# A change to a kernel

A Trainium2 kernel in raw Bass. Each change is traced through the code before it is run; then its result is given, and at the end why.

## The inputs

From the reference program:

~~~python
kernel_name = 'mk_cond_resid_d1_seqx_r2_bb4d94'
~~~

The reference program's inputs, by name, type and shape:

~~~text
x: float32 [64, 128, 512]
fside_16xSxS_0: float32 [16, 128, 128]
cond_64: float32 [64, 64]
mask_BxS_bk0: bool [64, 128]
L0_cond_g_in: float32 [512]
L0_cond_null_attn_bias: float32 [16]
L0_cond_Wq: float32 [512, 1024]
L0_cond_Wkv: float32 [512, 128]
L0_cond_Wo: float32 [1024, 512]
L0_cond_g_out: float32 [512]
~~~

## The kernel

This version passes the check below. Parts that the changes do not touch are left out, as marked.

~~~python
from contextlib import ExitStack
import concourse.bass as bass
from concourse import mybir
F32 = mybir.dt.float32
F32R = mybir.dt.float32r
U8 = mybir.dt.uint8
ALU = mybir.AluOpType
ACT = mybir.ActivationFunctionType
P = 128
B, N, DIM = 64, 128, 512
H, DH = 16, 64
INNER = H * DH
EPS = 1e-5
SCALE = DH ** -0.5
MASKED = 1e38
KT = DIM // P
WP = 4
KX = 2
XT = KT // KX
BY_PE = 2
OT = INNER // P
GB = 2
TOK = GB * N
GROUPS = B // GB
HC = 4
HALF = N // 2
BLK = 32
BOT, TOP = 2 * N, 2 * HALF
WIDE = N + HALF
CB = H // HC
CG = GB * CB
PAIRS = GROUPS // 2
CP = 2 * CG
QT = INNER // P
WBLOCKS = (BOT + TOP) // BLK
PLAN = {"pv": 6, "heads": 6, "out": 7, "stats": 8, "norm": 8, "add": 10}
PLAN_63 = PLAN | {"add": 8}
TAIL = 5
LAG_T = 2
FRONT = {
    0: [("q", 6, 0), ("q", 7, 0)],
    1: [("kv", 0, 1)],
    2: [("q", 0, 1)],
    4: [("q", 1, 1), ("q", 2, 1)],
# ... lines 45 to 59 stand in the diff
    [(1, 0), (1, 1), (1, 2), (1, 3), (0, 0), (0, 1)],
)
def attention_block(nc, x, attn_bias, null_kv, mask, g_in, null_bias, wq, wkv, wo, g_out, out):
    x_pairs = x.rearrange("(q r) p d -> q p r d", r=2 * GB)
    out_pairs = out.rearrange("(q r) p d -> q p r d", r=2 * GB)
    mask_pairs = mask.rearrange("(q r) n -> q (r n)", r=2 * GB)
    with ExitStack() as ctx:
        def sb(name, shape, dt=F32):
            return ctx.enter_context(nc.sbuf_tensor(name, shape, dt))
        def psum(name, shape):
            return ctx.enter_context(nc.psum_tensor(name, shape, F32))
        def sem(name):
            return ctx.enter_context(nc.semaphore(name))
        small = sb("small", [P, 64])
        columns = iter(range(64))
        def cols(width, rows=P):
            first = [next(columns) for _ in range(width)][0]
            return small[0:rows, first:first + width]
        ident = sb("ident", [P, P])
# ... lines 79 to 82 left out
        bias_c = sb("bias_c", [P, CB, BOT + TOP])
        nb_row = sb("nb_row", [P, CB, 2])
        gin_col = cols(KT)
        gout_row = sb("gout_row", [P, DIM])
        nk_col = cols(1, rows=DH)
        k_shift = cols(1, rows=DH)
# ... lines 89 to 94 stand in the diff
        mask_u8 = sb("mask_u8", [P, 2, GB, N], U8)
        mask_add = sb("mask_add", [P, 2, GB, N])
        x_stats = sb("x_stats", [P, GB, 6])
        x_mv = sb("x_mv", [P, GB, 2])
        x_var = cols(GB)
        x_rstd = cols(GB)
# ... lines 101 to 110 left out
        q_sb = sb("q_sb", [P, 2, CB, 2, TOK])
# ... lines 112 to 128 left out
        ps_s = [psum(f"ps_s{e}", [P, 512]) for e in range(2)]
# ... lines 130 to 132 left out
        ld_cols, ld_rows = sem("ld_cols"), sem("ld_rows")
        ld_wkv = sem("ld_wkv")
        ld_gout = sem("ld_gout")
        ld_wq, ld_wo = [sem(f"ld_wq{i}") for i in range(WP)], [sem(f"ld_wo{i}") for i in range(WP)]
        ld_bias = sem("ld_bias")
        ld_x = [sem(f"ld_x{i}") for i in range(2)]
        ld_split = sem("ld_split")
        ld_v = sem("ld_v")
        ld_res = [sem(f"ld_res{i}") for i in range(2)]
# ... lines 142 to 147 stand in the diff
        wq_hi_made, wq_lo_made, wo_hi_made = sem("wq_hi_made"), sem("wq_lo_made"), sem("wo_hi_made")
        wo_lo_by_dve, wo_lo_by_pool = sem("wo_lo_by_dve"), sem("wo_lo_by_pool")
        shifts_made = sem("shifts_made")
        bias_shifted, bias_made = sem("bias_shifted"), sem("bias_made")
        mask_made = sem("mask_made")
        x_stat_made, x_mv_made, x_var_made = sem("x_stat_made"), sem("x_mv_made"), sem("x_var_made")
        x_rstd_made, x_mr_made, x_shift_made = sem("x_rstd_made"), sem("x_mr_made"), sem("x_shift_made")
        xn_made = sem("xn_made")
        x_turned_made = sem("x_turned_made")
        proj_done = sem("proj_done")
        xt_hi_made, xt_lo_made = sem("xt_hi_made"), sem("xt_lo_made")
        k_made, v_raw_made, v_made = sem("k_made"), sem("v_raw_made"), sem("v_made")
        q_made = sem("q_made")
        s_done, s_read = sem("s_done"), sem("s_read")
        bias_b_made = sem("bias_b_made")
        exp_made, inv_made, nrm_made = sem("exp_made"), sem("inv_made"), sem("nrm_made")
        wt_made = sem("wt_made")
        pv_done, o_hi_made, o_lo_made = sem("pv_done"), sem("o_hi_made"), sem("o_lo_made")
        o_done = sem("o_done")
        y_stat_made, y_mv_made, y_var_made, y_rstd_made, y_shift_made = (
            sem("y_stat_made"), sem("y_mv_made"), sem("y_var_made"), sem("y_rstd_made"), sem("y_shift_made"))
        y_nrm_made, y_g_made, y_out_made = sem("y_nrm_made"), sem("y_g_made"), sem("y_out_made")
        COL_LOADS, ROW_LOADS, BIAS_LOADS, V_LOADS = 4, 2, 8, 8
        SPLITS = (N // BLK) * (P // BLK)
        wkv_raw = y_nrm[:, 0]
        def wq_piece(w, i):
            return w[:, :, INNER // WP * i:INNER // WP * (i + 1)]
        def wo_piece(w, i):
            return w[:, OT // WP * i:OT // WP * (i + 1)]
        def raw_piece(i, k):
            return w_raw[:, i].rearrange("p (k n) -> p k n", k=k)
        def wait(eng, s, value):
            if isinstance(value, int) and value <= 0:
                return
            eng.wait_ge(s, value)
# ... lines 183 to 193 left out
            body(PAIRS - 2, False, False, False)
            body(PAIRS - 1, False, False, True)
        def three_ahead(p, t, loads, last):
            if t // CG and loads:
                yield 2 * p + 4, p + 2, 0
            elif not (t // CG or last):
# ... lines 200 to 207 stand in the diff
            for back in range(-3, 4):
                plan = PLAN_63 if last and back == 3 else PLAN
                if 4 * back + plan[what] == t and not (first and back < 0):
                    yield 2 * GB * p + back, back
        def of_tile(ps):
            return ps[:, 0:2 * N].rearrange("p (c l q) -> p c l q", c=CB, l=2)
        def place_of(o, g):
            return o[:, g // 2].rearrange("p c (l h q) -> p c l h q", l=2, h=2)[:, :, :, g % 2]
        def bank_of(slot, kind, i):
            return ps_proj[(slot + (i if kind == "x" else USE[kind, i])) % 2]
        def proj_count(f, kind, i):
            before = USES * f + XT * (min(f, BY_PE - 1) + 1 if isinstance(f, int) else BY_PE)
            return before - XT + i + 1 if kind == "x" else before + USE[kind, i] + 1
        def halves_of(f, slot, i, from_pe):
            k = slice(KX * i, KX * (i + 1))
            if from_pe:
                turned = bank_of(slot, "x", i)[:]
            else:
                turned = x_turned[:, k].rearrange("p k n -> p (k n)")
            return turned, *(xt[:, slot, k].rearrange("p k n -> p (k n)") for xt in (xt_hi, xt_lo))
# ... lines 228 to 235 stand in the diff
        block = ctx.enter_context(nc.Block())
        @block.sync
        def _(sp):
            def load_x(q, k):
                sp.dma_start(x_in[:, k], x_pairs[q, :, GB * k:GB * (k + 1), :]).then_inc(ld_x[k], 16)
            def load_mask(q, k):
                sp.dma_start(mask_u8[:, k].rearrange("p b n -> p (b n)"),
                             mask_pairs[q, TOK * k:TOK * (k + 1)].partition_broadcast(P)).then_inc(ld_mask[k], 16)
            def load_x_and_mask(q, k):
                sp.wait_ge(xn_made, GB * (2 * q + k - 1))
                apart(sp)
                sp.wait_ge(mask_made, 2 * q + k - 1)
                apart(sp)
                load_x(q, k)
                load_mask(q, k)
            def load_res(q, i):
                sp.dma_start(x_res[:, i % GB], x_pairs[q, :, i, :]).then_inc(ld_res[i % GB], 16)
            def split_x(f):
                wait(sp, xn_made, GB * (f + 1))
                apart(sp)
                wait(sp, x_turned_made, f - BY_PE)
# ... lines 257 to 261 left out
            def spread_v(f):
                wait(sp, v_raw_made, f + 1)
                apart(sp)
                wait(sp, v_made, f)
                apart(sp)
                for a in range(2):
                    for i in range(P // BLK):
                        sp.dma_start(v_rep[BLK * i:BLK * (i + 1), a],
                                     v_raw[DH + BLK * a:DH + BLK * (a + 1)]).then_inc(ld_v, 16)
            def store(p, back, reload):
                b = back % GB
                sp.wait_ge(y_out_made, 2 * GB * p + back + 1)
                apart(sp)
                sp.dma_start(out_pairs[p + back // (2 * GB), :, back % (2 * GB), :], y_out[:, b]).then_inc(stored[b], 16)
                if reload:
                    load_res(p + (back + 2) // (2 * GB), (back + 2) % (2 * GB))
            for b in range(GB):
                sp.sem_inc(stored[b], 16)
# ... lines 280 to 314 stand in the diff
                if first:
                    split_x(BY_PE)
                else:
                    store(p, -2, True)
                spread_v(2 * p + 1)
                if not last:
# ... lines 321 to 339 left out
            for b in range(GB):
                sp.wait_ge(stored[b], 16 * GROUPS + 16)
        @block.tensor
        def _(pe):
            def scores(p, t):
                m, slot, b = CP // 2 * p + t // 2, t // CG, t // CB % GB
                wait(pe, s_read, 4 * m)
                if t // CB % GB == 0:
                    wait(pe, q_made, QT * (2 * p + t // CG) + HC // 2 * (t % CB) + 4)
                    if t % CB == 0:
                        wait(pe, k_made, 2 * (2 * p + t // CG) + 2)
# ... lines 351 to 363 left out
            def values(p, batch, back):
                slot, b = back // GB % 2, back % GB
                wait(pe, wt_made, CB * batch + CB)
# ... lines 367 to 384 left out
            def project_out(batch):
                todo = [(o, w, 2 * c + u) for u in range(2) for c in range(CB)
                        for o, w in ((o_hi, wo_hi), (o_hi, wo_lo), (o_lo, wo_hi))]
                for j, (o, w, i) in enumerate(todo):
                    if j % (len(todo) // 2) == 0:
                        wait(pe, o_lo_made, 4 * batch + 2 + 2 * (i % 2))
                    mm = pe.matmul(ps_o[:], o[:, i % 2, i // 2], w[:, i], start=(j == 0), stop=(j == len(todo) - 1))
                mm.then_inc(o_done, 1)
# ... lines 393 to 397 left out
            def front(f, slot, kind, i):
                ps = bank_of(slot, kind, i)
                by_pe = isinstance(f, int) and f < BY_PE
                if kind == "x":
                    wait(pe, q_made, QT * f - XT + i + 1)
                    if i == 0:
                        wait(pe, xn_made, GB * (f + 1))
                    for j in range(KX * GB):
# ... lines 406 to 411 stand in the diff
                    mm = project(ps, slot, wkv_hi, wkv_lo, slice(0, 2 * DH))
                else:
                    if i == 0 and not by_pe:
                        wait(pe, q_made, QT * f)
                    elif i == 1:
                        wait(pe, v_raw_made, f + 1)
                    elif i > 1:
                        wait(pe, q_made, QT * f + i - 1)
                    if isinstance(f, int) and f == 0:
# ... lines 421 to 442 stand in the diff
        @block.vector
        def _(dve):
            def logits(n, t):
                s = t % 2
                wait(dve, bias_b_made, n + 1)
                wait(dve, s_done, 2 * (n - s) + 4)
                wait(dve, exp_made, n - 1)
                apart(dve)
                for i, (bias, out_) in enumerate(zip(bot_top(bias_b[:, s]), (logit_bot[:, s], logit_top[:, s]))):
                    keys_ = bias.shape[2]
# ... lines 453 to 458 left out
            def inverse(n, t):
                s = t % 2
                wait(dve, exp_made, n + 1)
                wait(dve, nrm_made, n - 1)
                nc.vector.reciprocal(w_inv[:, s], w_sum[:, s]).then_inc(inv_made, 1)
            def transposed(n, batch, t):
                s, c, par = t % 2, t % CB, t // CB % 2
                wait(dve, nrm_made, n + 1)
                if c == 0:
                    wait(dve, pv_done, 8 * (batch - 1))
                nc.vector.transpose(wt[:, par, :, c], w_nrm[:, s]).then_inc(wt_made, 1)
            def heads_lo(batch, g):
                wait(dve, o_hi_made, 4 * batch + g + 1)
                wait(dve, o_done, batch)
                nc.vector.scalar_tensor_tensor(out=place_of(o_lo, g), in0=of_tile(ps_pv[g]), scalar=nv_col[:, 0:1],
                                               in1=place_of(o_hi, g).bitcast(F32), op0=ALU.add,
                                               op1=ALU.subtract).then_inc(o_lo_made, 1)
# ... lines 476 to 485 left out
            def x_stats_of(q, k):
                f = 2 * q + k
                wait(dve, ld_x[k], 16 * q + 16)
                for b in range(GB):
                    wait(dve, x_mv_made, GB * f + b - 1)
                    nc.vector.bn_stats(x_stats[:, b], x_in[:, k, b]).then_inc(x_stat_made, 1)
            def x_mean_var_of(f):
                wait(dve, x_shift_made, f)
                for b in range(GB):
                    wait(dve, x_stat_made, GB * f + b + 1)
                    apart(dve)
                    nc.vector.bn_aggr(x_mv[:, b], x_stats[:, b]).then_inc(x_mv_made, 1)
            def turned(f):
                wait(dve, ld_split, 16 * SPLITS * (f - BY_PE + 1))
                wait(dve, xt_lo_made, XT * f)
                nc.vector.transpose(x_turned[:].rearrange("p k (a j) -> p a k j", j=BLK),
                                    x_split[:].rearrange("p b a (k i) -> p (b a) k i", i=BLK)).then_inc(x_turned_made, 1)
            def x_low(f, slot, i, from_pe):
                x_raw, hi, lo = halves_of(f, slot, i, from_pe)
                wait(dve, xt_hi_made, XT * f + i + 1)
                nc.vector.tensor_tensor(lo, x_raw, hi.bitcast(F32), ALU.subtract).then_inc(xt_lo_made, 1)
            def mask_of(f, k):
                wait(dve, ld_mask[k], 8 * (f - k) + 16)
                wait(dve, bias_b_made, CG * (f - 1))
                nc.vector.tensor_scalar(mask_add[:, k], mask_u8[:, k], MASKED, -MASKED, ALU.mult,
                                        ALU.add).then_inc(mask_made, 1)
            def spread_v_of(f, slot):
                wait(dve, ld_v, 16 * V_LOADS * (f + 1))
                wait(dve, pv_done, 8 * (2 * f - 2))
                nc.vector.transpose(v32[:, slot].rearrange("p b j (a d) -> p a (b j) d", a=2),
                                    v_rep[:].rearrange("p a (j k) -> p a j k", k=BLK)).then_inc(v_made, 1)
            def front(f, slot, kind, i):
                if kind == "x":
                    x_low(f, slot, i, True)
                elif kind == "q":
                    wait(dve, proj_done, proj_count(f, kind, i))
                    nc.vector.tensor_copy(q_sb[:, slot, i // 2, i % 2], bank_of(slot, kind, i)[:, 0:TOK]).then_inc(q_made, 1)
# ... lines 523 to 526 left out
            nc.vector.memset(logit_top[:, :, :, HALF:HALF + 1], 0.0).then_inc(filled, 1)
            x_stats_of(0, 0)
            x_mean_var_of(0)
            dve.wait_ge(ld_cols, 16 * COL_LOADS)
            dve.wait_ge(wkv_hi_made, KT)
            for k in range(KT):
                nc.vector.scalar_tensor_tensor(
                    out=wkv_lo[:, k], in0=wkv_raw[:, 2 * DH * k:2 * DH * (k + 1)], scalar=gin_col[:, k:k + 1],
                    in1=wkv_hi[:, k].bitcast(F32), op0=ALU.mult, op1=ALU.subtract).then_inc(wkv_lo_made, 1)
            nc.vector.tensor_scalar(k_shift[:], nk_col[:], -SCALE, None, ALU.mult).then_inc(shifts_made, 1)
            nc.vector.tensor_scalar(v_shift[:], nv_col[:], -1.0, None, ALU.mult).then_inc(shifts_made, 1)
            mask_of(0, 0)
            def wq_low(i):
                dve.wait_ge(wq_hi_made, KT * (i + 1))
                for k in range(KT):
                    nc.vector.scalar_tensor_tensor(
                        out=wq_piece(wq_lo, i)[:, k], in0=raw_piece(i, KT)[:, k], scalar=gin_col[:, k:k + 1],
                        in1=wq_piece(wq_hi, i)[:, k].bitcast(F32), op0=ALU.mult,
                        op1=ALU.subtract).then_inc(wq_lo_made, 1)
            def wo_low(i):
# ... lines 547 to 577 stand in the diff
                        early = parts[:1] if not list(due("heads", p, t, first, last)) else []
                        if t < CP:
                            logits(n, t)
                        for done in due("stats", p, t, first, last):
                            out_stats(*done)
                        for part in early:
# ... lines 584 to 596 left out
                            front(*part)
                        for lag in (LAG_T, LAG_T - 1):
                            if live(t, LAG_T, first, last):
                                transposed(n - lag, 2 * GB * p + (t - LAG_T) // CB, (t - lag) % CP)
                        if t < CP:
                            inverse(n, t)
# ... lines 603 to 618 stand in the diff
                                x_mean_var_of(f)
                        if t % CG == STEP_V:
                            spread_v_of(2 * p + t // CG, t // CG)
                        if t % 2 and t % CG != STEP_HEADS - 1:
                            inverse(n, t)
                        if t % CG == STEP_XL and not last:
# ... lines 625 to 628 left out
        def _(act):
            def exponentials(n, t, late):
# ... lines 631 to 642 left out
            def heads_hi(batch, g):
                wait(act, pv_done, 8 * batch + 8)
                wait(act, o_done, batch)
                nc.scalar.activation(place_of(o_hi, g), of_tile(ps_pv[g]), ACT.Identity,
                                     bias=nv_col[:, 0:1]).then_inc(o_hi_made, 1)
# ... lines 648 to 652 left out
            def x_norm(f, slot):
                wait(act, x_shift_made, f + 1)
                if isinstance(f, int) and 0 < f <= BY_PE:
                    wait(act, proj_done, proj_count(f - 1, "x", XT - 1))
                if not (isinstance(f, int) and f <= BY_PE):
                    wait(act, ld_split, 16 * SPLITS * (f - BY_PE))
# ... lines 659 to 665 left out
            def x_high(f, slot, i, from_pe):
                x_raw, hi, lo = halves_of(f, slot, i, from_pe)
                if from_pe:
                    wait(act, proj_done, proj_count(f, "x", i))
                else:
                    wait(act, x_turned_made, f - BY_PE + 1)
                    wait(act, proj_done, proj_count(f - 2, "q", QT - 1))
                nc.scalar.copy(hi, x_raw).then_inc(xt_hi_made, 1)
            def front(f, slot, kind, i):
                if kind == "x":
                    x_high(f, slot, i, True)
                elif kind == "kv":
                    ps = bank_of(slot, kind, i)
                    wait(act, proj_done, proj_count(f, kind, i))
                    for half in range(2):
                        nc.scalar.activation(keys[DH * half:DH * (half + 1), slot].rearrange("p b n -> p (b n)"),
                                             ps[0:DH, 0:TOK], ACT.Identity,
                                             bias=k_shift[:, 0:1], scale=SCALE).then_inc(k_made, 1)
# ... lines 684 to 697 stand in the diff
                for k in range(KT):
                    nc.scalar.activation(wq_piece(wq_hi, i)[:, k], raw_piece(i, KT)[:, k], ACT.Copy,
                                         scale=gin_col[:, k:k + 1]).then_inc(wq_hi_made, 1)
# ... lines 701 to 728 stand in the diff
                        for g in range(4):
                            heads_hi(batch, g)
                    if t < CP and t % CG == STEP_HEADS:
                        exponentials(n, t, 1)
                    if t < CP:
                        exponentials(n, t, 0)
                    for done in due("norm", p, t, first, last):
# ... lines 736 to 744 stand in the diff
                        for f, q, k in three_ahead(p, t, loads, last):
                            x_norm(f, k)
            run_pairs_ahead(act, body)
        @block.gpsimd
        def _(pool):
            def masked_bias(n, g, t):
                slot, b, c, s = t // CG % 2, t // CB % GB, t % CB, t % 2
                if t % CG == 0:
                    wait(pool, mask_made, g + 1)
                wait(pool, s_read, 2 * (n - 1))
                for out_, bias in zip(bot_top(bias_b[:, s]), bot_top(bias_c[:, c])):
                    keys_ = out_.shape[2]
                    key_mask = mask_add[:, slot, b, 0:keys_].unsqueeze(1).to_broadcast([P, 2, keys_])
                    ins = nc.gpsimd.tensor_tensor(out_, bias, key_mask, ALU.add)
                ins.then_inc(bias_b_made, 1)
            def normalize(n, t):
                s = t % 2
                wait(pool, inv_made, n + 1)
                wait(pool, wt_made, n - 1)
                for i, (out_, w_exp) in enumerate(zip(bot_top(w_nrm[:, s]), (exp_bot, exp_top))):
                    keys_ = out_.shape[2]
                    ins = nc.gpsimd.tensor_tensor(out_, w_exp[:, s, :, 0:keys_],
                                                  w_inv[:, s, 2 * i:2 * i + 2].unsqueeze(2).to_broadcast([P, 2, keys_]),
                                                  ALU.mult)
                ins.then_inc(nrm_made, 1)
            def x_rstd_of(f):
                wait(pool, x_mv_made, GB * (f + 1))
                wait(pool, x_rstd_made, f)
                nc.gpsimd.tensor_tensor(x_var[:], x_mv[:, :, 1], eps_col[:], ALU.add).then_inc(x_var_made, 1)
# ... lines 774 to 777 left out
                wait(pool, x_shift_made, f)
                nc.gpsimd.tensor_tensor(x_mr[:], x_mv[:, :, 0], x_rstd[:], ALU.mult).then_inc(x_mr_made, 1)
                wait(pool, x_mr_made, f + 1)
                nc.gpsimd.tensor_tensor(x_shift[:], x_mr[:], minus_one[:], ALU.mult).then_inc(x_shift_made, 1)
            def y_scale(batch, back):
# ... lines 783 to 785 left out
                nc.gpsimd.tensor_tensor(y_var[:, c], y_mv[:, b, 1:2], eps_col[:, 0:1], ALU.add).then_inc(y_var_made, 1)
# ... lines 787 to 792 left out
            def residual(batch, back):
                b = back % GB
                wait(pool, y_nrm_made, batch + 1)
                nc.gpsimd.tensor_tensor(y_nrm[:, b], y_nrm[:, b], gout_row[:], ALU.mult).then_inc(y_g_made, 1)
                wait(pool, y_g_made, batch + 1)
                wait(pool, ld_res[b], stored_before(batch, b) + 16)
                wait(pool, stored[b], stored_before(batch, b) + 16)
                nc.gpsimd.tensor_tensor(y_out[:, b], y_nrm[:, b], x_res[:, b], ALU.add).then_inc(y_out_made, 1)
            def stored_before(batch, b):
                return 8 * (batch - b)
            nc.gpsimd.memset(ident[:], 0.0).then_inc(ident_zero, 1)
# ... lines 804 to 838 stand in the diff
                    if t % 2 == 0 and t < CP - 2 * last:
                        for ahead in range(2, 4):
                            masked_bias(n + ahead, 2 * p + (t + ahead) // CG, (t + ahead) % CP)
                    if t % CG == STEP_STATS and t < CP:
                        for f, q, k in three_ahead(p, t, loads, last):
                            x_rstd_of(f)
                    if t < CP:
                        normalize(n, t)
                    if first and t == PLAN["add"]:
# ... lines 848 to 855 stand in the diff
def kernel(**inputs):
    import numpy as _np
    import concourse.bacc as _bacc
    from concourse import mybir as _mybir
    from concourse.bass_utils import run_bass_kernel_spmd as _run
    nc = _bacc.Bacc("TRN2", target_bir_lowering=False, num_devices=1)
# ... lines 862 to 870 left out
~~~

## The check

Each version is built for the chip and then run in the instruction-level simulator with its race detector on. The run must end, and the outputs must be finite and agree with the reference within bounds. A version can fail by a data race, a semaphore race, a deadlock, NaN or inf, wrong values, a read of memory that it has not written, or a refusal by the build. The simulator fills memory that was never written with NaN and refuses most reads of bytes that still belong to an earlier tile. The race detector takes semaphore waits and drains, with what follows from them, as order. Queue order serves between TensorE's matmuls and transposes, except in the row-tile case below; on another engine it does not order a compute instruction's write after an earlier compute instruction's read, whatever the distance. It also counts as data races, when nothing orders them, two engines on one PSUM bank and 32-partition quadrant, reads included; two matmuls from different row tiles of one tiling mode into one bank and quadrant; and two Pool instructions in which different Q7 cores both read or both write the same 16 partitions, the cores being counted from each operand's start partition. A wait on an engine's compute instruction covers its earlier compute instructions. Most reads of SBUF or PSUM bytes last written under another tensor's name are refused, padding included.

## Change 1, to the kernel above

~~~diff
--- before.py
+++ after.py
@@ -45,15 +45,10 @@
     5: [("q", 3, 1), ("q", 4, 1)],
     6: [("q", 5, 1)],
 }
-FRONT_FIRST = FRONT | {
-    0: [("q", 4, 0), ("q", 5, 0)],
-    1: [("q", 6, 0), ("q", 7, 0), ("x", 0, 1), ("x", 1, 1)],
-    2: [("kv", 0, 1), ("q", 0, 1)],
-}
 PARTS = [("kv", 0)] + [("q", i) for i in range(QT)]
 USE = {part: j for j, part in enumerate(PARTS)}
 USES = len(PARTS)
-PROLOGUE = [("x", 0), ("x", 1)] + PARTS[:USE["q", 4]]
+WARM = 30
 STEP_HEADS, STEP_KV, STEP_STATS, STEP_TURN, STEP_XH, STEP_V, STEP_XN, STEP_XL, STEP_MASK = 2, 2, 3, 3, 3, 3, 5, 7, 7
 ITEMS = (
     [(1, 0), (1, 1), (1, 2), (0, 0)],
@@ -89,6 +84,7 @@
         nv_col = cols(1)
         v_shift = cols(1)
         minus_one = cols(2)
+        causal = sb("causal", [P, HALF])
         eps_col = cols(2)
         pow_col = cols(2)
         x_in = sb("x_in", [P, 2, GB, DIM])
@@ -142,6 +138,7 @@
         ld_mask = [sem(f"ld_mask{i}") for i in range(2)]
         stored = [sem(f"stored{i}") for i in range(2)]
         ident_zero, ident_made = sem("ident_zero"), sem("ident_made")
+        causal_zero, causal_made = sem("causal_zero"), sem("causal_made")
         filled = sem("filled")
         waits_taken = sem("waits_taken")
         wkv_hi_made, wkv_lo_made = sem("wkv_hi_made"), sem("wkv_lo_made")
@@ -200,8 +197,8 @@
                 yield 2 * p + 3, p + 1, 1
         def bot_top(row):
             return row[:, 0:BOT].rearrange("p (e n) -> p e n", e=2), row[:, BOT:].rearrange("p (e n) -> p e n", e=2)
-        def steps(last):
-            return range(CP + (TAIL if last else 0))
+        def steps(first, last):
+            return range(CG if first else 0, CP + (TAIL if last else 0))
         def live(t, lag, first, last):
             return not (first and t < lag) and t - lag < CP
         def due(what, p, t, first, last):
@@ -228,8 +225,7 @@
         def front_parts(p, t, first, last):
             if t >= CP:
                 return
-            table = FRONT_FIRST if first and t < CG else FRONT
-            for kind, i, ahead in table.get(t % CG, ()):
+            for kind, i, ahead in FRONT.get(t % CG, ()):
                 if last and t // CG + ahead == 2:
                     continue
                 yield 2 * p + t // CG + ahead, (t // CG + ahead) % 2, kind, i
@@ -280,35 +276,30 @@
             load_x(0, 0)
             sp.dma_start(wkv_raw.rearrange("p (k n) -> p k n", k=KT),
                          wkv.rearrange("(k p) n -> p k n", p=P)).then_inc(ld_wkv, 16)
-            sp.dma_start(gin_col[:], g_in.rearrange("(k p) -> p k", p=P),
-                         allow_slow_non_contiguous=True).then_inc(ld_cols, 16)
-            sp.dma_start(nk_col[:], null_kv[0].rearrange("(d o) -> d o", o=1)).then_inc(ld_cols, 16)
-            for half in range(2):
-                sp.dma_start(nv_col[DH * half:DH * (half + 1)],
-                             null_kv[1].rearrange("(d o) -> d o", o=1)).then_inc(ld_cols, 16)
-            load_mask(0, 0)
-            null_by_head = null_bias.rearrange("(c u e) -> u c e", u=2, e=2)
+            for i in range(WP):
+                sp.dma_start(raw_piece(i, KT), wq_piece(wq.rearrange("(k p) n -> p k n", p=P), i)).then_inc(ld_wq[i], 16)
             by_head = attn_bias.rearrange("(c u e) i j -> u e i c j", u=2, e=2)
             for u in range(2):
                 up = slice(HALF * u, HALF * (u + 1))
-                sp.dma_start(nb_row[up], null_by_head[u].partition_broadcast(HALF),
-                             allow_slow_non_contiguous=True).then_inc(ld_rows, 16)
                 for e in range(2):
                     sp.dma_start(bias_c[up, :, N * e:N * (e + 1)], by_head[u, e, HALF:N]).then_inc(ld_bias, 16)
                     sp.dma_start(bias_c[up, :, BOT + HALF * e:BOT + HALF * (e + 1)],
                                  by_head[u, e, 0:HALF, :, 0:HALF]).then_inc(ld_bias, 16)
             load_x(0, 1)
             load_mask(0, 1)
-            sp.dma_start(gout_row[:], g_out.partition_broadcast(P)).then_inc(ld_gout, 16)
-            for i in range(WP):
+            def load_wo(i):
                 sp.wait_ge(wq_lo_made, KT * (i + 1))
                 sp.dma_start(raw_piece(i, OT // WP),
                              wo_piece(wo.rearrange("(k p) n -> p k n", p=P), i)).then_inc(ld_wo[i], 16)
-                if i == 1:
-                    spread_v(0)
+            load_wo(0)
+            load_x_and_mask(1, 0)
+            load_wo(1)
+            spread_v(0)
+            load_wo(2)
+            load_wo(3)
             for i in range(GB):
                 load_res(0, i)
-            load_x_and_mask(1, 0)
+            sp.dma_start(gout_row[:], g_out.partition_broadcast(P)).then_inc(ld_gout, 16)
             def body(p, first, loads, last):
                 if not last:
                     load_x_and_mask(p + 1, 1)
@@ -406,6 +397,8 @@
                         k, b = KX * i + j // GB, j % GB
                         mm = pe.transpose(ps[:, N * j:N * (j + 1)], xn[:, b, P * k:P * (k + 1)], ident[:])
                 elif kind == "kv":
+                    if isinstance(f, int) and f == 0:
+                        pe.wait_ge(wkv_lo_made, KT)
                     if not by_pe:
                         wait(pe, q_made, QT * f - 1)
                     wait(pe, xt_lo_made, XT * (f + 1))
@@ -421,22 +414,44 @@
                         wait(pe, wq_lo_made, KT * (i * WP // QT + 1))
                     mm = project(ps, slot, wq_hi, wq_lo, slice(P * i, P * (i + 1)))
                 mm.then_inc(proj_done, 1)
-            pe.wait_ge(ident_made, 1)
-            for kind, i in PROLOGUE:
-                if kind == "kv":
-                    pe.wait_ge(wkv_lo_made, KT)
-                front(0, 0, kind, i)
+            def first_group():
+                pe.wait_ge(ident_made, 1)
+                for _ in range(WARM):
+                    pe.transpose(ps_s[0][:, 0:P], ident[:], ident[:])
+                for i in range(XT):
+                    front(0, 0, "x", i)
+                front(0, 0, "kv", 0)
+                for i in range(4):
+                    front(0, 0, "q", i)
+                scores(0, 0)
+                for i in range(4, QT):
+                    front(0, 0, "q", i)
+                scores(0, 2)
+                for i in range(XT):
+                    front(1, 1, "x", i)
+                front(1, 1, "kv", 0)
+                front(1, 1, "q", 0)
+                scores(0, 4)
+                front(1, 1, "q", 1)
+                front(1, 1, "q", 2)
+                scores(0, 6)
+                front(1, 1, "q", 3)
+                front(1, 1, "q", 4)
+                values(0, 0, 0)
+                front(1, 1, "q", 5)
+                pe.wait_ge(wo_lo_by_dve, WP // 2)
+                pe.wait_ge(wo_lo_by_pool, WP // 2)
+                project_out(0)
             def body(p, first, last):
-                for t in steps(last):
+                if first:
+                    first_group()
+                for t in steps(first, last):
                     if t % 2 == 0 and t < CP:
                         scores(p, t)
                     for batch, back in due("pv", p, t, first, last):
                         values(p, batch, back)
                     for f, slot, kind, i in front_parts(p, t, first, last):
                         front(f, slot, kind, i)
-                    if first and t == PLAN["out"]:
-                        pe.wait_ge(wo_lo_by_dve, WP // 2)
-                        pe.wait_ge(wo_lo_by_pool, WP // 2)
                     for batch, back in due("out", p, t, first, last):
                         project_out(batch)
             run_pairs(pe, body)
@@ -547,31 +562,69 @@
                 dve.wait_ge(wo_hi_made, i + 1)
                 nc.vector.tensor_tensor(wo_piece(wo_lo, i), raw_piece(i, OT // WP), wo_piece(wo_hi, i).bitcast(F32),
                                         ALU.subtract).then_inc(wo_lo_by_dve, 1)
-            def shift_bias():
-                dve.wait_ge(ld_rows, 16 * ROW_LOADS)
-                dve.wait_ge(ld_bias, 16 * BIAS_LOADS)
-                for cols_, keys_ in ((slice(0, BOT), N), (slice(BOT, BOT + TOP), HALF)):
-                    part = bias_c[:, :, cols_].rearrange("p c (e n) -> p c e n", e=2)
-                    nc.vector.tensor_tensor(part, part, nb_row[:].unsqueeze(3).to_broadcast([P, CB, 2, keys_]),
-                                            ALU.subtract).then_inc(bias_shifted, 1)
-            between = {
-                ("x", 1): lambda: (wq_low(0), wq_low(1)),
-                ("q", 0): lambda: shift_bias(),
-                ("q", 1): lambda: (x_stats_of(0, 1), x_mean_var_of(1), wq_low(2)),
-                ("q", 2): lambda: wq_low(3),
-            }
-            first_extras = {
-                1: lambda: mask_of(1, 1),
-                2: lambda: (x_stats_of(1, 0), x_mean_var_of(BY_PE)),
-                4: lambda: wo_low(2),
-                5: lambda: wo_low(3),
-            }
-            for part in PROLOGUE:
-                front(0, 0, *part)
-                if part in between:
-                    between[part]()
+            def first_group():
+                def q_copies(f, *tiles):
+                    for i in tiles:
+                        front(f, f, "q", i)
+                def turn(t):
+                    for s in range(2):
+                        transposed(t + s, t // CB, t + s)
+                def x_low_of(f, from_pe):
+                    for i in range(XT):
+                        x_low(f, f % 2, i, from_pe)
+                x_low_of(0, True)
+                wq_low(0)
+                q_copies(0, 0)
+                wq_low(1)
+                q_copies(0, 1)
+                wq_low(2)
+                q_copies(0, 2, 3)
+                wq_low(3)
+                logits(0, 0)
+                x_stats_of(0, 1)
+                x_mean_var_of(1)
+                logits(1, 1)
+                inverse(0, 0)
+                x_stats_of(1, 0)
+                x_mean_var_of(2)
+                inverse(1, 1)
+                logits(2, 2)
+                x_low_of(1, True)
+                logits(3, 3)
+                turn(0)
+                inverse(2, 2)
+                mask_of(1, 1)
+                wo_low(2)
+                inverse(3, 3)
+                q_copies(1, 0)
+                logits(4, 4)
+                logits(5, 5)
+                turn(2)
+                q_copies(1, 1)
+                inverse(4, 4)
+                wo_low(3)
+                inverse(5, 5)
+                q_copies(1, 2)
+                spread_v_of(0, 0)
+                logits(6, 6)
+                logits(7, 7)
+                turn(4)
+                q_copies(1, 3)
+                inverse(6, 6)
+                q_copies(1, 4)
+                inverse(7, 7)
+                turned(BY_PE)
+                for g in range(4):
+                    heads_lo(0, g)
+                q_copies(1, 5)
+                mask_of(2, 0)
+                x_low_of(BY_PE, False)
+                x_stats_of(1, 1)
+                x_mean_var_of(3)
             def body(p, first, loads, last):
-                for t in steps(last):
+                if first:
+                    first_group()
+                for t in steps(first, last):
                     n = CP * p + t
                     parts = list(front_parts(p, t, first, last))
                     if t % 2 == 0:
@@ -603,16 +656,12 @@
                     else:
                         for part in parts:
                             front(*part)
-                    if first and t in first_extras:
-                        first_extras[t]()
                     if t < CP:
                         if not last:
-                            if t % CG == STEP_TURN and not (first and t < CG):
+                            if t % CG == STEP_TURN:
                                 turned(2 * p + t // CG + 2)
                             if t % CG == STEP_MASK:
                                 mask_of(2 * p + t // CG + 2, t // CG)
-                            if first and t == STEP_XL:
-                                turned(BY_PE)
                         if t % CG == STEP_STATS:
                             for f, q, k in three_ahead(p, t, loads, last):
                                 x_stats_of(q, k)
@@ -684,14 +733,24 @@
                     wait(act, ld_v, 16 * V_LOADS * f)
                     nc.scalar.activation(v_raw[DH:P], ps[DH:P, 0:TOK], ACT.Identity,
                                          bias=v_shift[DH:P, 0:1]).then_inc(v_raw_made, 1)
-            for i in range(WP):
-                act.dma_start(raw_piece(i, KT), wq_piece(wq.rearrange("(k p) n -> p k n", p=P), i)).then_inc(ld_wq[i], 16)
-            x_norm(0, 0)
+            act.dma_start(gin_col[:], g_in.rearrange("(k p) -> p k", p=P),
+                          allow_slow_non_contiguous=True).then_inc(ld_cols, 16)
+            act.dma_start(nk_col[:], null_kv[0].rearrange("(d o) -> d o", o=1)).then_inc(ld_cols, 16)
+            for half in range(2):
+                act.dma_start(nv_col[DH * half:DH * (half + 1)],
+                              null_kv[1].rearrange("(d o) -> d o", o=1)).then_inc(ld_cols, 16)
+            act.dma_start(mask_u8[:, 0].rearrange("p b n -> p (b n)"),
+                          mask_pairs[0, 0:TOK].partition_broadcast(P)).then_inc(ld_mask[0], 16)
+            null_by_head = null_bias.rearrange("(c u e) -> u c e", u=2, e=2)
+            for u in range(2):
+                act.dma_start(nb_row[HALF * u:HALF * (u + 1)], null_by_head[u].partition_broadcast(HALF),
+                              allow_slow_non_contiguous=True).then_inc(ld_rows, 16)
             act.wait_ge(ld_cols, 16 * COL_LOADS)
             act.wait_ge(ld_wkv, 16)
             for k in range(KT):
                 nc.scalar.activation(wkv_hi[:, k], wkv_raw[:, 2 * DH * k:2 * DH * (k + 1)], ACT.Copy,
                                      scale=gin_col[:, k:k + 1]).then_inc(wkv_hi_made, 1)
+            x_norm(0, 0)
             act.wait_ge(filled, 1)
             def wq_high(i):
                 act.wait_ge(ld_wq[i], 16)
@@ -701,28 +760,51 @@
             def wo_high(i):
                 act.wait_ge(ld_wo[i], 16)
                 nc.scalar.copy(wo_piece(wo_hi, i), raw_piece(i, OT // WP)).then_inc(wo_hi_made, 1)
-            between = {
-                ("x", 1): lambda: (wq_high(1), act.wait_ge(shifts_made, 2)),
-                ("kv", 0): lambda: wq_high(2),
-                ("q", 1): lambda: wq_high(3),
-                ("q", 3): lambda: x_norm(1, 1),
-            }
-            first_extras = {
-                1: lambda: (wo_high(0), wo_high(1)),
-                3: lambda: (x_norm(BY_PE, 0), wo_high(2)),
-                4: lambda: wo_high(3),
-            }
-            wq_high(0)
-            for part in PROLOGUE:
-                front(0, 0, *part)
-                if part in between:
-                    between[part]()
+            def first_group():
+                def q_copies(*tiles):
+                    for i in tiles:
+                        wait(act, proj_done, proj_count(0, "q", i))
+                        nc.scalar.copy(q_sb[:, 0, i // 2, i % 2], bank_of(0, "q", i)[:, 0:TOK]).then_inc(q_made, 1)
+                def soft(t):
+                    exponentials(t, t, 1)
+                    exponentials(t, t, 0)
+                def x_high_of(f, from_pe):
+                    for i in range(XT):
+                        x_high(f, f % 2, i, from_pe)
+                x_high_of(0, True)
+                wq_high(0)
+                act.wait_ge(shifts_made, 2)
+                front(0, 0, "kv", 0)
+                for i in range(1, WP):
+                    wq_high(i)
+                wo_high(0)
+                q_copies(4)
+                soft(0)
+                q_copies(5, 6)
+                x_norm(1, 1)
+                q_copies(7)
+                soft(1)
+                wo_high(1)
+                x_high_of(1, True)
+                x_norm(BY_PE, 0)
+                soft(2)
+                front(1, 1, "kv", 0)
+                soft(3)
+                wo_high(2)
+                soft(4)
+                wo_high(3)
+                soft(5)
+                soft(6)
+                soft(7)
+                for g in range(4):
+                    heads_hi(0, g)
+                x_high_of(BY_PE, False)
+                x_norm(3, 1)
             def body(p, first, loads, last):
-                for t in steps(last):
+                if first:
+                    first_group()
+                for t in steps(first, last):
                     n = CP * p + t
-                    for part in front_parts(p, t, first, last):
-                        if part[2] == "x":
-                            front(*part)
                     if t < CP and t % CG != STEP_HEADS:
                         exponentials(n, t, 1)
                     for batch, back in due("heads", p, t, first, last):
@@ -736,9 +818,7 @@
                         out_norm(*done)
                     if t < CP and t % CG == STEP_KV and not (last and t > CG):
                         front(2 * p + t // CG + 1, (t // CG + 1) % 2, "kv", 0)
-                    if first and t in first_extras:
-                        first_extras[t]()
-                    if not last and t < CP and t % CG == (STEP_XL if first and t < CG else STEP_XH):
+                    if not last and t < CP and t % CG == STEP_XH:
                         for i in range(XT):
                             x_high(2 * p + t // CG + 2, t // CG, i, False)
                     if t % CG == STEP_XN and t < CP:
@@ -804,35 +884,65 @@
             pool.wait_ge(ident_zero, 1)
             nc.gpsimd.affine_select(out=ident[:], in_=ident[:], compare_op=ALU.not_equal, fill=1.0, base=0,
                                     pattern=[[-1, P]], channel_multiplier=1).then_inc(ident_made, 1)
+            nc.gpsimd.memset(causal[:], 0.0).then_inc(causal_zero, 1)
+            pool.wait_ge(causal_zero, 1)
+            for u in range(2):
+                own = causal[HALF * u:HALF * (u + 1)]
+                nc.gpsimd.affine_select(out=own, in_=own, compare_op=ALU.is_ge, fill=-MASKED, base=0,
+                                        pattern=[[-1, HALF]], channel_multiplier=1).then_inc(causal_made, 1)
+            pool.wait_ge(causal_made, 2)
             pool.wait_ge(filled, 1)
             x_rstd_of(0)
-            def causal_bias():
-                for u in range(2):
-                    for keys_, part in ((N, bias_c[HALF * u:HALF * (u + 1), :, 0:BOT]),
-                                        (HALF, bias_c[HALF * u:HALF * (u + 1), :, BOT:])):
-                        for e in range(2):
-                            own = part[:, :, keys_ * (e + 1) - HALF:keys_ * (e + 1)]
-                            nc.gpsimd.affine_select(out=own, in_=own, compare_op=ALU.is_ge, fill=-MASKED, base=0,
-                                                    pattern=[[0, CB], [-1, HALF]],
-                                                    channel_multiplier=1).then_inc(bias_made, 1)
-                pool.wait_ge(bias_made, 8)
-            x_rstd_of(1)
-            pool.wait_ge(x_shift_made, 2)
-            pool.wait_ge(bias_shifted, 2)
-            causal_bias()
-            masked_bias(0, 0, 0)
-            masked_bias(1, 0, 1)
+            def make_bias(i):
+                cs = slice(2 * i, 2 * i + 2)
+                for k, part in enumerate((bias_c[:, cs, 0:BOT], bias_c[:, cs, BOT:])):
+                    part = part.rearrange("p c (e n) -> p c e n", e=2)
+                    shift = nb_row[:, cs].unsqueeze(3).to_broadcast(list(part.shape))
+                    nc.gpsimd.tensor_tensor(part, part, shift, ALU.subtract).then_inc(bias_shifted, 1)
+                pool.wait_ge(bias_shifted, 2 * i + 2)
+                for keys_, part in ((N, bias_c[:, cs, 0:BOT]), (HALF, bias_c[:, cs, BOT:])):
+                    own = part.rearrange("p c (e n) -> p c e n", e=2)[:, :, :, keys_ - HALF:keys_]
+                    mask_ = causal[:].unsqueeze(1).unsqueeze(1).to_broadcast(list(own.shape))
+                    nc.gpsimd.tensor_tensor(own, own, mask_, ALU.add).then_inc(bias_made, 1)
+                pool.wait_ge(bias_made, 2 * i + 2)
             def wo_low(i):
                 pool.wait_ge(wo_hi_made, i + 1)
                 nc.gpsimd.tensor_tensor(wo_piece(wo_lo, i), raw_piece(i, OT // WP), wo_piece(wo_hi, i).bitcast(F32),
                                         ALU.subtract).then_inc(wo_lo_by_pool, 1)
-            first_extras = {
-                1: lambda: wo_low(0),
-                2: lambda: x_rstd_of(BY_PE),
-                3: lambda: wo_low(1),
-            }
+            def first_group():
+                def bias(n):
+                    masked_bias(n, n // CG, n)
+                pool.wait_ge(ld_rows, 16 * ROW_LOADS)
+                pool.wait_ge(ld_bias, 16 * BIAS_LOADS)
+                make_bias(0)
+                bias(0)
+                bias(1)
+                make_bias(1)
+                x_rstd_of(1)
+                bias(2)
+                normalize(0, 0)
+                x_rstd_of(BY_PE)
+                bias(3)
+                normalize(1, 1)
+                bias(4)
+                wo_low(0)
+                normalize(2, 2)
+                bias(5)
+                normalize(3, 3)
+                bias(6)
+                normalize(4, 4)
+                bias(7)
+                wo_low(1)
+                normalize(5, 5)
+                bias(8)
+                normalize(6, 6)
+                bias(9)
+                normalize(7, 7)
+                x_rstd_of(3)
             def body(p, first, loads, last):
-                for t in steps(last):
+                if first:
+                    first_group()
+                for t in steps(first, last):
                     n = CP * p + t
                     for done in due("norm", p, t, first, last):
                         y_scale(*done)
@@ -848,8 +958,6 @@
                         pool.wait_ge(ld_gout, 16)
                     for done in due("add", p, t, first, last):
                         residual(*done)
-                    if first and t in first_extras:
-                        first_extras[t]()
             run_pairs_ahead(pool, body)
 _INS = ["x", "fside_16xSxS_0", "cond_64", "mask_BxS_bk0", "L0_cond_g_in", "L0_cond_null_attn_bias", "L0_cond_Wq",
         "L0_cond_Wkv", "L0_cond_Wo", "L0_cond_g_out"]
~~~

### Trace

1. Hunks in order.
- Tables: `FRONT_FIRST` and `PROLOGUE` go, `WARM = 30` comes.
- New SBUF `causal` [128, 64] and semaphores `causal_zero`, `causal_made`.
- `steps(first, last)` starts at CG = 8 in the first pair; `front_parts` uses only `FRONT`.
- SP: wq loads move here, small loads leave, `load_x_and_mask(1, 0)` and gout move.
- PE: `wkv_lo_made` wait inside `front`; `first_group` with warm transposes into `ps_s[0]`.
- DVE: explicit `first_group`; `shift_bias` gone.
- ACT: small loads and mask 0 on its queue; `x_norm(0, 0)` later; `first_group` copies q tiles 4 to 7.
- Pool: `causal` built, `make_bias` touches `bias_c` and `nb_row`, `first_group`.

2. Constants: CG=8, CP=16, QT=8, XT=2, USES=9. Does the first pair lose work of t=0..7? `due` with back=0 gives pv and heads at t=6 and out at t=7, all for batch 0. Each engine's `first_group` has them once. Stats at t=8 and add at t=10 remain in the loop, so the `ld_gout` wait at t=10 still runs. `three_ahead(0, 3)` gives f=3, k=1: `x_stats_of(1, 1)`, `x_mean_var_of(3)`, `x_rstd_of(3)`, `x_norm(3, 1)` are present. `mask_of(2, 0)`, `turned(2)`, x_high and x_low of 2 are present. At t=8 the loop transposes n=6,7 with batch (8-2)//4=1; `turn(0)`, `turn(2)`, `turn(4)` covered 0..5. The Pool made bias 0..9, and t=8 makes 10 and 11. `FRONT[0]` at t=8 gives q6, q7 of f=1; the PE did q0..q5. Nothing is missing or doubled.

3. proj_done numbering. f=0: x 1,2, kv 3, q 4..11. f=1: before=13, so x 12,13, kv 14, q0 15. PE order is x,x,kv,q0..7, then x,x,kv,q0..5. Agrees.

4. q_made now has two incrementers. DVE copies q0..3 and ACT copies q4..7. PE front for q4 waits only `QT * f + i - 1` = 3, so could q3's DVE increment and q4's ACT increment be unordered? Before q4 the PE runs `scores(0, 0)`, which waits q_made 0+0+4 = 4. Hence q4's matmul, and the ACT copy after proj_done 8, follow q3's copy. q5 waits 4, q6 waits 5, q7 waits 6. `scores(0, 2)` waits 8, so f=1 copies on DVE come after all ACT ones. Closed by the scores wait.

5. Projection banks. f=0: kv bank 0, q0 bank 1, q3 bank 0, q4 bank 1. While ACT reads q4 in bank 1, PE writes q5 in bank 0 (q3 was copied). q6 waits 5. x(1,0) uses bank 1 after q6 (wait 7), x(1,1) bank 0 after q7 (wait 8). kv(1) uses bank 1 with xt_lo_made 4; q0(1) bank 0 follows x_low; q1(1) waits v_raw_made 2. No bank meets two engines.

6. Warm transposes. They write `ps_s[0][:, 0:P]` from `ident` after `ident_made`. Do the scores, possibly from smaller row tiles, follow by queue order only? `scores(0, 0)` waits q_made 4, set by DVE after proj_done of later PE instructions, and such a wait covers the earlier ones. The internals of `scores` are partly left out; the warm data is read by nobody printed before the first s_done.

7. Pool mask. `memset` then wait `causal_zero` 1, then two affine_selects on partitions 0..63 and 64..127, then wait `causal_made` 2. The second has its operand starting at 64, so its cores differ from the memset's and from the later full reads; both boundaries carry a wait, as the Trainium skill's "GPSIMD Engine Reference" demands. `make_bias(i)`: part [128,2,2,128] or [128,2,2,64], shift broadcast to the same shape, three free dims. `bias_shifted` reaches 2i+2, then the causal add, `bias_made` 2i+2. bias 0,1 read c=0,1 from `make_bias(0)`; bias 2 reads c=2 after `make_bias(1)`. ld_rows 32 and ld_bias 128 precede. All operands are SBUF, legal for Pool.

8. Values. Formerly fill -1e38, now bias plus -1e38, which rounds to -1e38. With the key mask the sum is about -2e38, finite in fp32, as formerly. Rows: condition r - j ≥ 0 per half, over the last 64 keys of BOT and all 64 of TOP, as in the old select.

9. Loads. `ld_mask[0]`: the ACT queue gives the first 16; SP's `load_mask(1, 0)` comes after mask_made 1, which `mask_of(0, 0)` sets after ld_mask 16, so the increments are ordered. `load_x(1, 0)` waits xn_made 2. `load_wo(i)` overwrites raw piece i after wq_lo_made 4(i+1), which implies wq_high read it. `nv_col`, `gin_col`: both ACT and DVE wait ld_cols 64 before use. `ld_wq[i]` is waited in `wq_high`. ACT DMAs precede its first wait, so none is stuck.

10. Deadlock, early part. ACT: x_high 0, wq_high(0), shifts, kv, wq_high 1..3, then `wo_high(0)` needs `load_wo(0)` needs wq_lo_made 4; DVE supplies it after wq_hi 4. PE reaches scores(0,0) with q0..3 copied, wq_lo 8 present. DVE `logits(0, 0)` needs bias 0; Pool needs only loads and mask_made 1. ACT soft(0), q5, q6. `x_norm(1, 1)` needs x_shift 2: DVE x_mean_var 1 follows logits 0, Pool `x_rstd_of(1)` follows `make_bias(1)`. q7, soft(1). Pool bias 2 needs s_read 2; normalize 0 needs inverse 0, after logits 1. x_rstd 2 needs x_mean_var 2, which needs ld_x[0] 32, loaded after xn_made 2. All advance.

11. Middle. `scores(0, 2)` needs s_read 4, logits 1. DVE logits 2, x_low 1 (ACT x_high 1 comes before soft 2, after `wo_high(1)`), logits 3, turn(0) on nrm_made 2. Pool normalize 2 needs wt_made 1: met. ACT kv(1) needs ld_v 128: `spread_v(0)` follows `load_wo(1)`. DVE `wo_low(2)` needs wo_hi 3, ACT after soft(3), whose logits 3 were issued earlier. logits 4 needs scores(0,4), s_read 8: met. logits 5 needs bias 5, which follows normalize 2 on inv 3: met. `wo_low(3)` needs wo_high 3 after soft(4): met.

12. End. logits 7 needs bias 7, after normalize 4 (inv 5, wt 3): met. turn(4) needs nrm 6; inverse(5) and wt 4 precede. values(0,0,0) needs wt_made 4. `turned(2)` needs split_x(2), which needs xn_made 6 and, before it on SP, mask_made 2 from `mask_of(1, 1)` already done. heads_lo follows heads_hi, then q5(1), whose PE wait 12 is met by q3(1). `mask_of(2, 0)` needs bias_b 8: Pool has bias 7. Pool bias 8 needs mask_made 2. `x_norm(3)` needs ld_split for 2. No cycle.

13. Reuse across left-out lines. `exponentials` and the rest of `x_rstd_of` have unseen waits, but n, t and f arrive in the same order. If `x_rstd_of(2)` waits for xn_made 4, x_norm(1) does not depend on it. xt slot 0 for f=2 waits proj_done 11. `causal` adds 256 bytes per partition; the total cannot be formed.

14. Weighing. No fault was found. The riskiest new access is the split of q copies over ACT and DVE on one semaphore, closed by the q_made 4 wait in `scores(0, 0)`. The forecast is that the version will pass; the remaining doubt lies in left-out lines.

Verdict before the run: it passes the check (chance of passing: 84 in 100).

### Result

The version passed the check. It also gave the right result on a Trainium2 chip.

## Why change 1 passed

A near version failed with a data race:

~~~text
RaceCondition: Serialization hazard (Pool instruction with Q7 core 0 reading SBUF partitions 64-79 then Pool instruction with Q7 core 4 reading SBUF partitions 64-79): the earlier instruction is Pool instruction #10 and engine Pool is only synchronized with Pool instructions through #8 when the current instruction issues; two Q7 cores both reading, or both writing, the same 16 SBUF partitions at the same time can corrupt data and hang the Pool engine (seen on trn2 hardware). Make the Pool engine wait for the earlier instruction's completion before it issues the current one.
Earlier instruction:
[cut]
~~~

From that version to this one:

~~~diff
--- before.py
+++ after.py
@@ -891,4 +891,5 @@
                 nc.gpsimd.affine_select(out=own, in_=own, compare_op=ALU.is_ge, fill=-MASKED, base=0,
                                         pattern=[[-1, HALF]], channel_multiplier=1).then_inc(causal_made, 1)
+            pool.wait_ge(causal_made, 2)
             pool.wait_ge(filled, 1)
             x_rstd_of(0)
@@ -914,5 +915,4 @@
                 pool.wait_ge(ld_rows, 16 * ROW_LOADS)
                 pool.wait_ge(ld_bias, 16 * BIAS_LOADS)
-                pool.wait_ge(causal_made, 2)
                 make_bias(0)
                 bias(0)
~~~

The fragile place is the Pool prologue. The second `affine_select` works on `causal[HALF * u:HALF * (u + 1)]` with u=1, so its operand starts at partition 64 and Q7 core 0 reads partitions 64-79. The next Pool compute is in `x_rstd_of(0)`, whose `tensor_tensor` reads `x_mv[:, :, 1]` from partition 0, so core 4 reads 64-79. Different cores then read the same 16 partitions, though no data passes between them.

`pool.wait_ge(causal_made, 2)` directly after the loop separates the two. The waits on `filled` and `x_mv_made` are met by DVE increments and say nothing of the selects.

The near version had that wait only before `make_bias(0)`, after `x_rstd_of(0)`. Its message gives core 0 then core 4, both reading 64-79, with Pool synchronized only through #8. Likely #8 is the `causal` memset, covered by `causal_zero`, #10 the second select, and the later one the `x_var` add; the message names no buffer. The deciding rule comes from the message and the check's statement: two cores reading, or both writing, one 16-partition group need a completion wait between. The GPSIMD page states the neighbouring case, a read of what another core wrote, not this read against read. The near version was not run on a chip.

The trace in hindsight. Step 7 decided it: it placed the second select at start 64, saw that its cores differ from those of "the later full reads", and closed the boundary with the wait on `causal_made` 2. It did not name `x_rstd_of(0)` as the first such read, and it leaned on the page's stale-read warning, where the near version broke on read against read. Step 14 ranked the shared `q_made` higher; the `scores(0, 0)` wait on 4 does order those increments. Step 13, the `scores` internals in step 6, and the space total rested on left-out lines; the pass settles for the check that no race, deadlock or space refusal arises there, and the chip run gave the right result.

To carry over. When a Pool instruction is added whose operand starts at a partition other than 0, find the very next Pool instruction in which a different Q7 core reads, or writes, the same 16 partitions too, related data or not, and check that a wait that covers the earlier one, or an explicit drain, stands before it, not merely before the first reader of its result.
